# A change to a kernel

A Trainium2 kernel in raw Bass. Each change is traced through the code before it is run; then its result is given, and at the end why.

## The inputs

From the reference program:

~~~python
kernel_name = 'mk_perceiver_d4_seqx_r4_c803b6'
~~~

The reference program's inputs, by name, type and shape:

~~~text
x: float32 [2, 256, 256]
ctx_1024: float32 [2, 4096, 256]
L0_xattn_Wk: float32 [256, 256]
L0_xattn_Wv: float32 [256, 256]
L0_xattn_bv: float32 [256]
L0_xattn_Wq: float32 [256, 256]
L0_xattn_bq: float32 [256]
L0_xattn_Wo: float32 [256, 256]
L0_xattn_bo: float32 [256]
L0_attn_Wq: float32 [256, 256]
L0_attn_bq: float32 [256]
L0_attn_Wk: float32 [256, 256]
L0_attn_bk: float32 [256]
L0_attn_Wv: float32 [256, 256]
L0_attn_bv: float32 [256]
L0_attn_dist_emb: float32 [1023, 16]
L0_ffn_w_router: float32 [256, 8]
L0_ffn_w_up: float32 [7, 256, 1024]
L0_ffn_w_gate: float32 [7, 256, 1024]
L0_ffn_w_down: float32 [7, 1024, 256]
L0_ffn_ws_up: float32 [256, 1024]
L0_ffn_ws_gate: float32 [256, 1024]
L0_ffn_ws_down: float32 [1024, 256]
L1_xattn_ln_m_g: float32 [256]
L1_xattn_ln_m_b: float32 [256]
L1_xattn_ln_l_g: float32 [256]
L1_xattn_ln_l_b: float32 [256]
L1_xattn_Wq: float32 [256, 1024]
L1_xattn_Wkv: float32 [256, 2048]
L1_xattn_Wout: float32 [1024, 256]
L1_attn_Wq: float32 [256, 256]
L1_attn_Wk: float32 [256, 256]
L1_attn_Wv: float32 [256, 256]
L1_attn_Wo: float32 [256, 256]
L1_attn_Wbet: float32 [256, 16]
L1_attn_Wf: float32 [256, 16]
L1_attn_norm_w: float32 [256]
L1_ffn_Wg: float32 [256, 8]
L1_ffn_bg: float32 [8]
L1_ffn_W1: float32 [8, 256, 1024]
L1_ffn_b1: float32 [8, 1024]
L1_ffn_W2: float32 [8, 1024, 256]
L1_ffn_b2: float32 [8, 256]
L2_xattn_Wq: float32 [256, 256]
L2_xattn_bq: float32 [256]
L2_xattn_Wk: float32 [256, 256]
L2_xattn_bk: float32 [256]
L2_xattn_Wv: float32 [256, 256]
L2_xattn_bv: float32 [256]
L2_xattn_Wo: float32 [256, 256]
L2_xattn_bo: float32 [256]
L2_attn_ln1_g: float32 [256]
L2_attn_ln1_b: float32 [256]
L2_attn_Wqkv: float32 [256, 768]
L2_attn_bqkv: float32 [768]
L2_attn_Wo: float32 [256, 256]
L2_attn_bo: float32 [256]
L2_attn_ln2_g: float32 [256]
L2_attn_ln2_b: float32 [256]
L2_attn_W1: float32 [256, 1024]
L2_attn_b1: float32 [1024]
L2_attn_W2: float32 [1024, 256]
L2_attn_b2: float32 [256]
L2_ffn_expert_embeddings: float32 [8, 256]
L2_ffn_first_linear: float32 [8, 512, 256]
L2_ffn_second_linear: float32 [8, 256, 512]
L3_xattn_Wq: float32 [256, 256]
L3_xattn_bq: float32 [256]
L3_xattn_Wk: float32 [256, 256]
L3_xattn_bk: float32 [256]
L3_xattn_Wv: float32 [256, 256]
L3_xattn_bv: float32 [256]
L3_xattn_Wo: float32 [256, 256]
L3_xattn_bo: float32 [256]
L3_attn_W_in: float32 [1024, 256]
L3_attn_conv_w: float32 [512, 4]
L3_attn_conv_b: float32 [512]
L3_attn_W_x: float32 [96, 512]
L3_attn_W_dt: float32 [512, 64]
L3_attn_b_dt: float32 [512]
L3_attn_A_log: float32 [512, 16]
L3_attn_D_param: float32 [512]
L3_attn_W_out: float32 [256, 512]
L3_ffn_gate_w: float32 [16, 256]
L3_ffn_ws_in: float32 [256, 256]
L3_ffn_vs_in: float32 [256, 256]
L3_ffn_ws_out: float32 [256, 256]
L3_ffn_e_win: float32 [16, 256, 128]
L3_ffn_e_vin: float32 [16, 256, 128]
L3_ffn_e_wout: float32 [16, 128, 256]
~~~

## The kernel

This version passes the check below. Parts that the changes do not touch are left out, as marked.

~~~python
import itertools
from contextlib import ExitStack, contextmanager
import numpy as np
import concourse.bass as bass
from concourse import mybir
ALU = mybir.AluOpType
ACT = mybir.ActivationFunctionType
F32 = mybir.dt.float32
BF16 = mybir.dt.bfloat16
U32 = mybir.dt.uint32
AX = mybir.AxisListType.X
P = 128
B = 2
S = 256
D = 256
KC = D // P
# ... lines 17 to 19 left out
CTX = 4096
NH = 16
# ... lines 22 to 27 left out
        self.rows = self.all[0:ROOM], self.all[ROOM:2 * ROOM]
# ... lines 29 to 36 left out
        sems = [held.enter_context(nc.semaphore(n, num=row[i])) for i, n in enumerate(names)]
# ... lines 38 to 40 left out
            def _(pool):
                pool.drain()
        used = range(row[0], row[0] + len(names))
# ... lines 44 to 49 left out
        self.here, self.need = t.sem(name + "_here"), 16 * loads
class Tensors:
# ... lines 52 to 57 left out
    def sb(self, name, shape, dt=F32):
        return self.held.enter_context(self.nc.sbuf_tensor(name, shape, dt))
    def sem(self, name):
        return self.held.enter_context(self.nc.semaphore(name, num=next(NUMBERS["now"].lasting)))
    def ps(self, name, shape, dt=F32):
        return self.held.enter_context(self.nc.psum_tensor(name, shape, dt))
def keep_busy(nc, k, room, n):
    for _ in range(n):
# ... lines 66 to 80 left out
            def _(sp):
                sp.dma_start(gb[:, 0, :], gain).then_inc(load, 16)
                sp.dma_start(gb[:, 1, :], shift).then_inc(load, 16)
                if fetch is not None:
                    fetch(sp)
        elif fetch is not None:
            @block.sync
            def _(sp):
                fetch(sp)
# ... lines 90 to 143 left out
        def _(pe):
            turn_chunks(nc, k, pe, src, flip, chunks, turned, copied)
        @block.scalar
        def _(act):
            copy_chunks(nc, act, flip, dst, chunks, turned, copied)
# ... lines 149 to 169 left out
        here, loads = (load, 16 + 16 * (bias is not None)) if held is None else (held.here, held.need)
        if held is None:
            @block.sync
            def _(sp):
                sp.dma_start(wt[:, :, :], w).then_inc(load, 16)
                if bias is not None:
                    sp.dma_start(br[:, :], bias).then_inc(load, 16)
# ... lines 177 to 191 left out
        def _(act):
            copy_chunks(nc, act, flip, srcT, chunks, turned, copied)
# ... lines 194 to 207 left out
        here, loads = (load, 16 + 16 * (bias is not None)) if held is None else (held.here, held.need)
        if held is None:
            @block.sync
            def _(sp):
                sp.dma_start(wt[:, :, :], w).then_inc(load, 16)
                if bias is not None:
                    sp.dma_start(br[:, :], bias).then_inc(load, 16)
        @block.tensor
        def _(pe):
            pe.wait_ge(here, loads)
            for i in range(TT):
                for c in range(chunks):
                    m = nc.tensor.matmul(out[:, i, 0:D], srcT[:, c, i * P:(i + 1) * P], wt[:, c, :],
                                         start=(c == 0), stop=(c == chunks - 1))
                m.then_inc(mm, 1)
# ... lines 223 to 233 left out
def context_attention_one_head(nc, k, d):
    KT = CTX // P
    STEPS = KT // 2
    NB = CTX // 512
# ... lines 238 to 241 left out
    with Tensors(nc) as t:
# ... lines 243 to 247 left out
        V = t.sb("l0_values", [P, TT, D])
# ... lines 249 to 259 left out
        span = [slice(x * CTX // 4, (x + 1) * CTX // 4) for x in range(4)]
# ... lines 261 to 284 left out
                def _(sp):
                    fetch_more(sp)
# ... lines 287 to 298 left out
                def _(pool):
                    nc.gpsimd.memset(V1[:, :, D:D + 1], 1.0)
# ... lines 301 to 310 left out
                def _(dve):
                    for m in range(KC):
                        dve.wait_ge(ev, KC + m + 1)
                        nc.vector.tensor_copy(qkb[:, m, :], QK[:, m, :])
        names = "first_even first_odd casts peaks peak_read diag rows row_in seeded scored exps averaged divided normed stat var root rooted norm turned copied stored0 stored1".split()
        with Tensors(nc) as u, stage(nc, *["l0_" + n for n in names]) as (block, *sems):
            (first_even, first_odd, casts, peaks, peak_read, diag, rows, row_in, seeded, scored, exps, averaged, divided, normed, stat, var, root, rooted, norm, turned, copied,
             stored0, stored1) = sems
            stored = (stored0, stored1)
            pk = u.sb("l0_pk", [P, B, QT, NB])
# ... lines 321 to 556 left out
            def _(act):
                act.wait_ge(vo_mm, 1)
                nc.scalar.copy(wvo[:, :, :], pvo[:, 0, :, :]).then_inc(vo_copied, 1)
                for c in range(KC):
                    act.wait_ge(turned, c + 1)
                    nc.scalar.copy(OT[:, c, :], flip[:, c, :]).then_inc(copied, 1)
# ... lines 563 to 572 left out
def linear_T(nc, k, srcT, dstT, w, name, bias=None, out_chunks=KC, in_chunks=KC):
    with Tensors(nc) as t, stage(nc, name + "_load", name + "_mm", name + "_ev") as (block, load, mm, ev):
# ... lines 575 to 579 left out
        def _(sp):
            sp.dma_start(wt[:, :, :], w).then_inc(load, 16)
            if bias is not None:
                sp.dma_start(bt[:, :], bias).then_inc(load, 16)
# ... lines 584 to 594 left out
        def _(act):
            act.wait_ge(load, loads)
            for m in range(out_chunks):
# ... lines 598 to 600 left out
                else:
                    nc.scalar.copy(dstT[:, m, :], ps[:, m % 2, :]).then_inc(ev, 1)
def layer0_cross(nc, k, d):
    context_attention_one_head(nc, k, d)
HD16, HD64 = 16, 64
# ... lines 606 to 610 left out
class NarrowContext:
    LAYERS = ("L2x", "L3x")
    CHUNK, CRING, SRING = 512, 4, 3
    NCH, PER = CTX // CHUNK, CHUNK // P
    PIECES = list(itertools.product(range(B), range(2), range(CTX // 512)))
    SEMS = "c_here0 c_here1 c_here2 c_here3 mm read1 read2 read3 v_mm v_ev part1 part2 out0 out1 out2 v_out0 v_out1 v_out2".split()
    def __init__(self, nc, k, d, t):
        self.nc, self.k, self.d = nc, k, d
        self.w = t.sb("n_w", [P, len(self.LAYERS), 2, KC, D])
        self.bias = t.sb("n_b", [P, len(self.LAYERS), KC])
        self.w_here = t.sem("n_w_here0"), t.sem("n_w_here1")
        k.keys, k.values = {}, {}
        for pre in self.LAYERS:
            k.keys[pre] = nc.dram_tensor(pre + "_key_parts", (B, KC, 3, P, CTX), BF16, kind="Internal").ap()
            k.values[pre] = nc.dram_tensor(pre + "_values", (B, P, CTX // P, NH * (HD16 + 1)), F32, kind="Internal").ap()
    def room(self, t):
        self.cT = t.sb("n_cT", [P, self.CRING, KC, self.CHUNK])
        self.kst = t.sb("n_kst", [P, self.SRING, KC, 3, self.CHUNK], BF16)
        self.vst = t.sb("n_vst", [P, self.SRING, self.PER, NH, HD16 + 1])
        self.psk = t.ps("n_psk", [P, 4, 512])
        self.psv = t.ps("n_psv", [P, 2, 512])
    def load_weights(self, sp):
# ... lines 633 to 643 stand in the diff
        return sum(b for b, _, _ in mine[:q])
    class Share:
        turns = TILES + 2
        @staticmethod
        def load(sp, q):
            b, l, j = mine[q]
            if q >= CRING:
                sp.wait_ge(mm, KC * (q - CRING + 1))
                if with_values(q - CRING + 1):
                    sp.wait_ge(v_mm, PER // 2 * with_values(q - CRING + 1))
            sp.dma_start(cx.cT[:, q % CRING, :, :], d["ctxT"][b][:, :, j * CHUNK:(j + 1) * CHUNK]).then_inc(c_here[q % CRING], 16)
        @staticmethod
        def begin(sp):
# ... lines 657 to 676 stand in the diff
                if s < N:
                    sp.wait_ge(outs[s], 16 * KC * len(range(s, N, SRING)))
                if s < with_values(N):
                    sp.wait_ge(v_outs[s], 16 * len(range(s, with_values(N), SRING)))
        @staticmethod
        def products(pe, weights=()):
            def keys(n):
                q, m = divmod(n, KC)
                l = mine[q][1]
                if weights and m == 0 and (q == 0 or l != mine[q - 1][1]):
                    pe.wait_ge(weights[l], 32)
                if m == 0:
                    pe.wait_ge(c_here[q % CRING], 16 * (q // CRING + 1))
                if n >= 4:
                    pe.wait_ge(read3, n - 3)
                for c in range(KC):
                    i = nc.tensor.matmul(cx.psk[:, n % 4, :], cx.w[:, l, 0, c, m * P:(m + 1) * P], cx.cT[:, q % CRING, c, :],
                                         start=(c == 0), stop=(c == KC - 1), skip_group_check=True)
                i.then_inc(mm, 1)
            def values(n):
                q, r = divmod(n, PER // 2)
                l = mine[q][1]
                y = PER // 2 * with_values(q) + r
                if y >= 2:
                    pe.wait_ge(v_ev, y - 1)
# ... lines 702 to 722 left out
        def reads(act, n):
            def read(n, part):
                q, m = divmod(n, KC)
                act.wait_ge((mm, part1, part2)[part], n + 1)
                nc.scalar.activation(cx.kst[:, q % SRING, m, part, :], cx.psk[:, n % 4, :], ACT.Identity,
                                     bias=cx.bias[:, mine[q][1], m:m + 1]).then_inc((read1, read2, read3)[part], 1)
# ... lines 729 to 745 left out
def narrow_attention(nc, k, d, pre, KPd, Vd, OT):
    hd, UH, NU, VW, RING = HD16, 4, 4, HD16 + 1, 4
    STEPS = CTX // P
    SCALE = float(hd) ** -0.5
    UNITS = B * NU
    NJ = CTX // 512
# ... lines 752 to 754 left out
    CHUNK, CRING, SRING = 512, 4, 3
    NCH, PER = CTX // CHUNK, CHUNK // P
# ... lines 757 to 762 left out
    with Tensors(nc) as u, stage(nc, *[pre + "_" + n for n in names]) as (block, *sems):
        (w_here, wv_here, q_mm, q_act, part1, part2, sel_mm, sel_in, masked, masked_more, scratch_out, qs_in, kh_in0, kh_in1, ks_in0, ks_in1, v_in0, v_in1, cleared,
         ones_rows, ones_in, c_here0, c_here1, c_here2, c_here3, v_mm, v_ev, v_out0, v_out1, v_out2, turn, turn_read, wide, wide_read, peak, scored, exps, averaged, o_copied, chain) = sems
        kh_in, ks_in, v_in, c_here, v_outs = (kh_in0, kh_in1), (ks_in0, ks_in1), (v_in0, v_in1), (c_here0, c_here1, c_here2, c_here3), (v_out0, v_out1, v_out2)
# ... lines 767 to 771 left out
        vst = u.sb(pre + "_vvst", [P, SRING, PER, NH, VW])
# ... lines 773 to 776 left out
        qp = u.sb(pre + "_qp", [P, 3, KC, T], BF16)
# ... lines 778 to 781 left out
        V = u.sb(pre + "_V", [P, 2, STEPS, UH * VW])
        pk = u.sb(pre + "_pk", [P, 2, UH * QT, NJ])
# ... lines 784 to 800 left out
        def _(sp):
            def stack(n, which=range(3)):
                b, c, half = where(n)
# ... lines 804 to 808 left out
            def values(n):
                b, x = divmod(n, NU)
                sp.dma_start(V[:, n % 2, :, :], Vd[b][:, :, x * UH * VW:(x + 1) * UH * VW]).then_inc(v_in[n % 2], 16)
            def leading(n):
                b, c, half = where(n)
# ... lines 814 to 864 left out
        def _(pe):
# ... lines 866 to 886 left out
            def products(n, first, last):
# ... lines 888 to 1040 left out
        def _(dve):
            links, taken = [0], [0]
            def link(i):
                links[0] += 1
                i.then_inc(chain, 1)
                dve.wait_ge(chain, links[0])
# ... lines 1047 to 1138 left out
def latent_attention(nc, k, d, pre, OT):
    hd, RING, GROUPS = HD64, 6, B * 4
    UNITS = KC * GROUPS
    KT = (CTX + S) // P
    STEPS = KT // 2
    NBLK = CTX // 512
    SLOTS = STEPS
    ALL = STEPS * UNITS
    PAIRS, TILES = ALL // 2, SLOTS * GROUPS
    KLEAD, VLEAD, VRING, BRING = 12, 9, SLOTS + 4, 3
# ... lines 1149 to 1153 left out
    with Tensors(nc) as u_, stage(nc, *[pre + "_" + n for n in names]) as (block, *sems):
# ... lines 1155 to 1158 left out
        V = u_.sb(pre + "_V", [P, VRING, 2, 4, hd])
        K = u_.sb(pre + "_K", [P, KC, CTX])
        KL = u_.sb(pre + "_KL", [P, 2, KC, S])
        Kb = u_.sb(pre + "_Kb", [P, BRING, 512], BF16)
        w = u_.sb(pre + "_w", [P, 2, 3, KC, D])
        Q = u_.sb(pre + "_Q", [P, 2, KC, S])
        Qb = u_.sb(pre + "_Qb", [P, 2, KC, S], BF16)
        pk = u_.sb(pre + "_pk", [P, KC, QT, 2, NBLK + 1])
# ... lines 1167 to 1506 left out
            def link(i):
                links[0] += 1
                i.then_inc(chain, 1)
                dve.wait_ge(chain, links[0])
# ... lines 1511 to 1605 left out
def experts(nc, k, pieces, name, n_experts, chunks, body, kind, weights, b1=None):
    gated = kind == "swiglu"
    NIN = 2 if gated else 1
    PW = 2 * (NIN * KC * P + D)
    PIECES = body * chunks // 2
    STEPS = body * chunks
# ... lines 1612 to 1633 left out
            def _(sp):
                if b1 is not None:
                    sp.dma_start(bt[:, :], b1[it]).then_inc(w_here, 16)
                for p in range(PIECES):
                    sp.dma_start(wt[:, p, :], pieces[it * PIECES + p]).then_inc(loads[p], 16)
            @block.gpsimd
            def _(pool):
                nc.gpsimd.tensor_copy(wi[:, :, :], weights[:, :, bass.ds(it * body, body)]).then_inc(w_here, 1)
# ... lines 1642 to 1709 left out
def route(nc, k, d, name, E, kind, W, capacity=0, pos=None, loaded=None, held=None):
# ... lines 1711 to 1722 left out
        kp = t.sb(name + "_kp", [P, TT, 2, E])
        at = t.sb(name + "_at", [P, TT, 2, E])
# ... lines 1725 to 1728 left out
        here, LOADS = (loaded.here, loaded.loads) if K2 else (held.here, held.need)
# ... lines 1730 to 1761 left out
            def link(i):
                links[0] += 1
                i.then_inc(chain, 1)
                dve.wait_ge(chain, links[0])
# ... lines 1766 to 1838 left out
    E, CH, MT, RING = 8, 8, 10, 3
    PER = CH // 2
# ... lines 1841 to 1856 left out
            def _(pe):
                keep_busy(nc, k, spare[:, :], 8)
            @block.vector
            def _(dve):
                nc.vector.memset(zeros[:, :], 0.0).then_inc(zeroed, 1)
# ... lines 1862 to 1873 left out
        with stage(nc, *[name + "_" + n for n in names]) as (block, *sems):
# ... lines 1875 to 2052 left out
                def link(i):
                    links[0] += 1
                    i.then_inc(chain, 1)
                    dve.wait_ge(chain, links[0])
# ... lines 2057 to 2125 left out
    loaded.bg = t.sb(name + "_bg", [P, E])
    loaded.here = t.sem(name + "_here")
# ... lines 2128 to 2135 left out
def layer1_ff(nc, k, d):
    E, CH, CAP = 8, 8, -(-12 * T * 2 // 80)
    CW, TAIL = 160, 32
    RING, PER = 6, CH // 2
    PW = 2 * (KC * P + D)
    GROUPS = ((0, 3), (3, 6), (6, 8))
    KT = E + 2
    name = "f1e"
    with Tensors(nc) as t:
        W = t.sb("f1_W", [P, TT, E])
# ... lines 2146 to 2158 left out
            def _(sp):
                loaded.issue(sp)
                sp.dma_start(bt[:, :], d["f1_b1"]).then_inc(small, 16)
                sp.dma_start(iota[:, :], d["slot_iota"]).then_inc(small, 16)
                load_expert(sp, 0)
# ... lines 2164 to 2166 left out
        with stage(nc, *[name + "_" + n for n in names]) as (block, *sems):
# ... lines 2168 to 2344 left out
def layer2_ff(nc, k, d):
    E, CH, CAP = 8, 4, T // 8
    PER, PW, KT = CH // 2, 2 * (KC * P + D), E // 2
    name = "f2e"
    with Tensors(nc) as t:
        W = t.sb("f2_W", [P, TT, E])
# ... lines 2351 to 2361 left out
            def _(sp):
                loaded.issue(sp)
                sp.dma_start(iota[:, :], d["slot_iota"][:, 0:CAP]).then_inc(small, 16)
                load_expert(sp, 0)
# ... lines 2366 to 2368 left out
        with stage(nc, *[name + "_" + n for n in names]) as (block, *sems):
# ... lines 2370 to 2380 left out
            def _(sp):
                for e in range(1, E):
                    load_expert(sp, e)
            @block.gpsimd
            def _(pool):
                pool.wait_ge(marked, 1)
                nc.gpsimd.tensor_tensor(GW[:, :, :, :], G[:, :, :, :], W[:, :, :].unsqueeze(3).broadcast_to([P, TT, E, CAP]),
                                        ALU.mult).then_inc(weighted, 1)
# ... lines 2389 to 2477 left out
        W = t.sb("f3_W", [P, TT, 18])
# ... lines 2479 to 2482 left out
        e, _, h = ins[0].shape
# ... lines 2484 to 2518 left out
    held.loads = q_load, k_load, v_load = [t.sem(pre + "_" + n + "_load") for n in "qkv"]
# ... lines 2520 to 2528 left out
def latent_projections(nc, k, d, pre, held, qT, kT, V, fetch=None):
# ... lines 2530 to 2537 left out
            def _(sp):
                fetch(sp)
# ... lines 2540 to 2554 left out
        def _(act):
            for n, dst in enumerate((qT, kT)):
                act.wait_ge(loads[n], 32)
                for m in range(KC):
                    act.wait_ge(qk_mm, n * KC + m + 1)
                    nc.scalar.activation(dst[:, m, :], psT[:, n * KC + m, :], ACT.Identity, bias=bqk[:, n, m:m + 1])
        @block.vector
        def _(dve):
            nc.vector.memset(V[:, :, D:D + HD16], 0.0)
            dve.wait_ge(v_load, 32)
            for i in range(TT):
                dve.wait_ge(v_mm, i + 1)
                nc.vector.tensor_tensor(V[:, i, 0:D], psv[:, i, 0:D], bv[:, :], ALU.add)
# ... lines 2568 to 2576 left out
def self_attention(nc, k, d, pre, held, qT, kT, V, O, relative):
    hd, HPC, RW = HD16, P // HD16, 3 * P
    N = B * NH
# ... lines 2580 to 2588 left out
    with Tensors(nc) as u:
        names = "masked scaled_keys rel_dve rel_act rel out0 out1 out2 out3 add0 add1 add2 add3 add4 add5 add6 add7 scored summed peak expd turned pT_done av evicted flipped chain scaled added".split()
        with stage(nc, *[pre + "_" + n for n in names]) as (block, *sems):
# ... lines 2592 to 2605 left out
            if relative:
                kz = u.sb(pre + "_kz", [P, MR, S])
                keys = u.sb(pre + "_keys", [P, KC, T])
# ... lines 2609 to 2612 left out
            else:
                keys = kT
# ... lines 2615 to 2619 left out
            def _(sp):
                if not relative:
                    return
                def store(n):
                    sp.wait_ge((rel_act, rel_dve)[n % 2], 4 * (n // 2 + 1))
                    sp.dma_start(scratch[n % NH].rearrange("x p w -> p x w"), rows[:, n % 4, :, :]).then_inc(outs[n % 4], 16)
                def shifted(n):
# ... lines 2627 to 2630 left out
                    at = scratch[n % NH]
# ... lines 2632 to 2658 left out
            def _(pe):
# ... lines 2660 to 2687 left out
                def products(p, x):
# ... lines 2689 to 2756 left out
            def _(dve):
                links = [0]
                def link(i):
                    links[0] += 1
                    i.then_inc(chain, 1)
                    dve.wait_ge(chain, links[0])
# ... lines 2763 to 2778 left out
                def normalize(f):
                    b, _, c, _ = where(4 * f)
                    first = 4 * f % HPC // 2
# ... lines 2782 to 2851 left out
def layer0_self(nc, k, d):
    k.rel_scratch = nc.dram_tensor("offset_rows", (NH, 4, P, 3 * P), F32, kind="Internal").ap()
    with Tensors(nc) as t:
# ... lines 2855 to 2859 left out
        V = t.sb("s0_V", [P, TT, D + HD16])
# ... lines 2861 to 2865 left out
        def _(dve):
            nc.vector.tensor_tensor(dst[:, :, :], dst[:, :, :], src[:, :, :], ALU.add)
# ... lines 2868 to 2876 left out
def rotate(nc, k, held, both, name):
    with Tensors(nc) as t, stage(nc, name + "_mm", name + "_a", name + "_b") as (block, mm, ca, cb):
        load, rot, tab = held.here, held.rot, held.tab
        tmp = t.sb(name + "_tmp", [P, 2, KC, T])
# ... lines 2881 to 2883 left out
        def _(pe):
            pe.wait_ge(load, 32)
            for n, xT in enumerate(both):
                for c in range(KC):
                    nc.tensor.matmul(ps[:, n, c, :], rot[:, :], xT[:, c, :], start=True, stop=True).then_inc(mm, 1)
            keep_busy(nc, k, spare[:, :], 16)
# ... lines 2890 to 2901 left out
def layer2_self(nc, k, d):
    with Tensors(nc) as t:
# ... lines 2904 to 2906 left out
            def _(dve):
                nc.vector.tensor_copy(X0[:, :, :], k.X[:, :, :])
        W = t.sb("s2_W", [P, TT, 1])
        b2 = t.sb("s2_b2", [P, D])
        b2_load = t.sem("s2_b2_load")
        with Tensors(nc) as u:
            weights = latent_weights(u, d, "s2")
            tables = attention_tables(u, d, "s2", False)
            turns = rotation_ahead(u, d, "s2r")
# ... lines 2916 to 2926 left out
            V = u.sb("s2_V", [P, TT, D + HD16])
# ... lines 2928 to 2935 left out
            def _(dve):
                nc.vector.memset(W[:, :, :], 1.0)
                dve.wait_ge(b2_load, 16)
                nc.vector.tensor_tensor(X0[:, :, :], X0[:, :, :], b2[:, :].unsqueeze(1).broadcast_to([P, TT, D]), ALU.add)
        experts(nc, k, d["s2_pieces"], "s2e", 1, 8, 1, "gelu_erf", W, b1=d["s2_b1"])
        add_to(nc, k.X, X0, "s2a")
def self_layouts(a, i, rows, cols, spread):
# ... lines 2943 to 2972 left out
    a["rope_swap"] = swap
    inv = (1.0 / 10000.0 ** (np.arange(0, HD16, 2, dtype=np.float32) / HD16)).astype(np.float32)
    fr = np.arange(S, dtype=np.float32)[:, None] * inv[None, :]
    emb = np.concatenate([fr, fr], -1).astype(np.float32)
    tab = np.stack([np.cos(emb), np.sin(emb)]).astype(np.float32).transpose(2, 0, 1)
    a["rope_tables"] = np.ascontiguousarray(np.tile(tab, (P // HD16, 1, B)))
VL = 4
VH = HD16 // VL
# ... lines 2981 to 3027 stand in the diff
        @block.gpsimd
        def _(pool):
            nc.gpsimd.memset(H[:, :, :, :], 0.0).then_inc(zeroed, 1)
# ... lines 3031 to 3051 stand in the diff
            link(nc.vector.memset(G[:, :, :, :], 0.0))
            diagonal = E[:, :, :, :].rearrange("p c t s -> p c (t s)")[:, :, 1:C8 * (C8 + 1):C8 + 2]
            link(nc.vector.memset(diagonal, 1.0))
            dve.wait_ge(load, 64)
# ... lines 3056 to 3159 stand in the diff
            nc.vector.memset(state_of(0), 0.0).then_inc(zero, 1)
            dve.wait_ge(zero, 1)
            for c in range(NB):
                rows_here(dve, c)
                if c >= 1:
                    dve.wait_ge(state, c)
                nc.vector.tensor_tensor(pu[:, c % UR, :, 0:C8 + 1, 0:HD16], rows[:, c, :, 0:HD16].unsqueeze(1).broadcast_to([P, VL, C8 + 1, HD16]),
                                        state_of(c).unsqueeze(2).broadcast_to([P, VL, C8 + 1, HD16]), ALU.mult).then_inc(chain, 1)
                if c >= 2:
                    outputs(c - 2)
                dve.wait_ge(chain, 2 * c + 1)
                dve.wait_ge(own_in, c + 1)
                nc.vector.reduce_sum(updates_of(c), pu[:, c % UR, :, 0:C8, :], AX).then_inc(update, 1)
                dve.wait_ge(update, c + 1)
                nc.vector.tensor_tensor(pu[:, c % UR, :, C8 + 1:2 * C8 + 1, 0:HD16], rows[:, c, 0:C8, WK].unsqueeze(1).broadcast_to([P, VL, C8, HD16]),
                                        updates_of(c).unsqueeze(3).broadcast_to([P, VL, C8, HD16]), ALU.mult).then_inc(chain, 1)
                dve.wait_ge(chain, 2 * c + 2)
# ... lines 3177 to 3193 stand in the diff
    with Tensors(nc) as t:
        oA = t.sb("d_oA", [P, S, VL])
        w = t.sb("d_w", [P, 3, KC, D])
        wg = t.sb("d_wg", [P, KC, 2 * HD16])
        nw = t.sb("g_nw", [P, D])
        load, nw_load = t.sem("d_load"), t.sem("g_load")
        cx = NarrowContext(nc, k, d, t)
        wo = projection_ahead(t, "dp", d, "d_wo")
        def fetch(sp):
            sp.dma_start(w[:, :, :, :], d["d_w3"]).then_inc(load, 16)
            sp.dma_start(wg[:, :, :], d["d_wg"]).then_inc(load, 16)
        layer_norm(nc, k, k.X, k.N, "dn", k.NT, fetch=fetch)
        with Tensors(nc) as u, stage(nc, "d_mm", "d_gmm", "d_silu", "d_sq", "d_root", "d_gate", "d_ready", "d_vready", "d_out") as (
                block, mm, gmm, silu, sq, root, gate, ready, vready, stored):
# ... lines 3208 to 3211 left out
            nrm = u.sb("d_nrm", [P, TT, NH])
# ... lines 3213 to 3216 left out
            def _(sp):
# ... lines 3218 to 3220 left out
                def store(n, src, i):
                    b, part = divmod(i, QT)
                    sp.dma_start(heads[n, b][:, part * P:(part + 1) * P, :].rearrange("h p e -> p h e"),
                                 src[:, i, :].rearrange("p (h e) -> p h e", h=NH)).then_inc(stored, 16)
# ... lines 3225 to 3230 left out
                for n in range(2):
                    sp.dma_start(gates[n].rearrange("b h s -> h b s"), g[n * NH:(n + 1) * NH, :].rearrange("h (b s) -> h b s", b=B)).then_inc(stored, 16)
# ... lines 3233 to 3235 left out
                sp.wait_ge(stored, 16 * (2 + 3 * TT))
# ... lines 3237 to 3262 left out
            def _(dve):
# ... lines 3264 to 3267 left out
                nc.vector.tensor_scalar(g[:, :], g[:, :], k.twos[0:2 * NH, 0:1], None, ALU.mult).then_inc(gate, 1)
# ... lines 3269 to 3271 left out
                nc.vector.reduce_sum(nrm[:, :, :], ss[:, :, :].rearrange("p i (h e) -> p i h e", h=NH), AX).then_inc(sq, 1)
                dve.wait_ge(sq, 2)
                nc.vector.tensor_scalar(nrm[:, :, :], nrm[:, :, :], 1e-12, None, ALU.add).then_inc(sq, 1)
                dve.wait_ge(root, 1)
                nc.vector.reciprocal(nrm[:, :, :], nrm[:, :, :]).then_inc(root, 1)
                dve.wait_ge(root, 2)
                for i in range(TT):
                    m = nc.vector.tensor_tensor(kk[:, i, :].rearrange("p (h e) -> p h e", h=NH), kk[:, i, :].rearrange("p (h e) -> p h e", h=NH),
                                                nrm[:, i, :].unsqueeze(2).broadcast_to([P, NH, HD16]), ALU.mult)
                m.then_inc(ready, 1)
        packed = nc.dram_tensor("delta_packed", (B, NH, S // C8 * (C8 + 1), ROW), F32, kind="Internal").ap()
# ... lines 3283 to 3291 stand in the diff
            ms = u.sb("g_ms", [P, TT, NH])
            ps = u.ps("g_ps", [P, QT, VL, P])
            spare = u.ps("g_spare", [P, P])
            @block.tensor
            def _(pe):
                for i in range(QT):
                    for x in range(VL):
                        m = nc.tensor.transpose(ps[:, i, x, :], oA[:, i * P:(i + 1) * P, x], k.ident[:, :])
                    m.then_inc(turned, 1)
                keep_busy(nc, k, spare[:, :], 20)
            @block.vector
            def _(dve):
                links = [0]
                def link(i):
                    links[0] += 1
                    i.then_inc(chain, 1)
                    dve.wait_ge(chain, links[0])
                for i in range(QT):
                    dve.wait_ge(turned, i + 1)
                    for b in range(B):
                        for x in range(VL):
                            m = nc.vector.tensor_copy(O[:, b * QT + i, :].rearrange("p (h y x) -> p h y x", h=NH, y=VH)[:, :, :, x],
# ... lines 3314 to 3326 left out
            def _(act):
                act.wait_ge(root, 1)
                nc.scalar.activation(ms[:, :, :], ms[:, :, :], ACT.Sqrt).then_inc(root, 1)
        project_tokens(nc, k, O, None, "dp", held=wo)
def layer3_self(nc, k, d):
# ... lines 3332 to 3335 left out
    with Tensors(nc) as t:
# ... lines 3337 to 3363 left out
            def _(sp):
                sp.dma_start(wx[:, :, :], d["m_wx"]).then_inc(dt_load, 16)
                sp.dma_start(wdt[:, :], d["m_wdt"]).then_inc(dt_load, 16)
                wo.issue(sp)
# ... lines 3368 to 3407 left out
        with Tensors(nc) as u, stage(nc, "n_mm", "n_ev", "n_dmm", "n_pre", "n_exp", "n_chain", "n_turned", "n_c_out") as (
# ... lines 3409 to 3452 left out
            def _(dve):
                links = [0]
                def link(i):
                    links[0] += 1
                    i.then_inc(chain, 1)
                    dve.wait_ge(chain, links[0])
# ... lines 3459 to 3476 left out
        with Tensors(nc) as u, stage(nc, "o_zero", "o_dx", "o_turned", "o_copied_dve", "o_copied_act", "o_scaled", "o_abar", "o_bu", "o_scan", "o_prod",
# ... lines 3478 to 3533 left out
            def _(act):
# ... lines 3535 to 3560 left out
                for hf in range(2):
                    half = slice(2 * hf * P, 2 * (hf + 1) * P)
# ... lines 3563 to 3573 left out
            def _(dve):
# ... lines 3575 to 3595 left out
                for hf in range(2):
                    half = slice(2 * hf * P, 2 * (hf + 1) * P)
# ... lines 3598 to 3629 left out
        k.X = t.sb("X", [P, TT, D])
        k.N = t.sb("N", [P, TT, D])
# ... lines 3632 to 3640 left out
            def _(sp):
                sp.dma_start(k.X[:, :, :], d["x"]).then_inc(load, 16)
                sp.dma_start(k.ident[:, :], d["ident"]).then_inc(load, 16)
                sp.dma_start(k.iota[:, :], d["iota16"]).then_inc(load, 16)
                sp.dma_start(k.twos[:, :], d["twos"]).then_inc(load, 16)
                sp.wait_ge(load, 64)
            @block.gpsimd
            def _(pool):
                nc.gpsimd.memset(k.onesb[:, :], 1.0)
                nc.gpsimd.memset(k.ones[:, :], 1.0)
            @block.vector
            def _(dve):
                dve.wait_ge(load, 64)
                nc.vector.tensor_scalar(k.less[:, :], k.ident[:, :], -1.0, None, ALU.mult)
# ... lines 3655 to 3659 left out
            def _(sp):
                sp.dma_start(out.rearrange("b (i p) f -> p (b i) f", p=P), k.X[:, :, :]).then_inc(stored, 16)
                sp.wait_ge(stored, 16)
# ... lines 3663 to 3696 left out
~~~

## The check

Each version is built for the chip and then run in the instruction-level simulator with its race detector on. The run must end, and the outputs must be finite and agree with the reference within bounds. A version can fail by a data race, a semaphore race, a deadlock, NaN or inf, wrong values, a read of memory that it has not written, or a refusal by the build. The simulator fills memory that was never written with NaN and refuses most reads of bytes that still belong to an earlier tile.

## Change 1, to the kernel above

~~~diff
--- before.py
+++ after.py
@@ -633,11 +633,11 @@
         for l, pre in enumerate(self.LAYERS):
             sp.dma_start(self.bias[:, l, :], self.d[pre + "_b2"][0][:, 1, :]).then_inc(self.w_here[l], 16)
             sp.dma_start(self.w[:, l, :, :, :], self.d[pre + "_w3"][0][:, 1:3]).then_inc(self.w_here[l], 16)
-def context_share(nc, k, d, cx, first, last, sems):
+def context_share(nc, k, d, cx, sems):
     (c_here0, c_here1, c_here2, c_here3, mm, read1, read2, read3, v_mm, v_ev, part1, part2, out0, out1, out2, v_out0, v_out1, v_out2) = sems
     c_here, outs, v_outs = (c_here0, c_here1, c_here2, c_here3), (out0, out1, out2), (v_out0, v_out1, v_out2)
     CRING, SRING, CHUNK, PER = cx.CRING, cx.SRING, cx.CHUNK, cx.PER
-    mine = cx.PIECES[first:last]
+    mine = cx.PIECES
     N = len(mine)
     TILES = KC * N
     def with_values(q):
@@ -657,20 +657,19 @@
             for q in range(1, min(CRING, N)):
                 Share.load(sp, q)
         @staticmethod
-        def transfers(sp):
-            for q in range(N):
-                b, l, j = mine[q]
-                for m in range(KC):
-                    sp.wait_ge(read3, KC * q + m + 1)
-                    sp.dma_start(k.keys[cx.LAYERS[l]][b, m][:, :, j * CHUNK:(j + 1) * CHUNK].rearrange("x p n -> p x n"),
-                                 cx.kst[:, q % SRING, m, :, :]).then_inc(outs[q % SRING], 16)
-                if b == 1:
-                    y = with_values(q)
-                    sp.wait_ge(v_ev, PER // 2 * (y + 1))
-                    sp.dma_start(k.values[cx.LAYERS[l]][b][:, j * PER:(j + 1) * PER, :],
-                                 cx.vst[:, y % SRING, :, :, :].rearrange("p t h e -> p t (h e)")).then_inc(v_outs[y % SRING], 16)
-                if q + CRING < N:
-                    Share.load(sp, q + CRING)
+        def transfer(sp, q):
+            b, l, j = mine[q]
+            for m in range(KC):
+                sp.wait_ge(read3, KC * q + m + 1)
+                sp.dma_start(k.keys[cx.LAYERS[l]][b, m][:, :, j * CHUNK:(j + 1) * CHUNK].rearrange("x p n -> p x n"),
+                             cx.kst[:, q % SRING, m, :, :]).then_inc(outs[q % SRING], 16)
+            if b == 1:
+                y = with_values(q)
+                sp.wait_ge(v_ev, PER // 2 * (y + 1))
+                sp.dma_start(k.values[cx.LAYERS[l]][b][:, j * PER:(j + 1) * PER, :],
+                             cx.vst[:, y % SRING, :, :, :].rearrange("p t h e -> p t (h e)")).then_inc(v_outs[y % SRING], 16)
+            if q + CRING < N:
+                Share.load(sp, q + CRING)
         @staticmethod
         def end(sp):
             for s in range(SRING):
@@ -2981,47 +2980,101 @@
 C8 = 8
 GROUP = 64
 ROW = 3 * HD16 + C8
-def delta_blocks(nc, k, d, heads, gates, packed, own, cx, last):
-    NB = GROUP // C8
-    NG = S // GROUP
-    with Tensors(nc) as t, stage(nc, "b_load", "b_zero", "b_chain", "b_prod", "b_used", "b_done", "b_out", *["bn_" + n for n in cx.SEMS]) as (
-            block, load, zeroed, chain, prod, used, done, stored, *shared):
-        share = context_share(nc, k, d, cx, 0, last, shared)
-        qkv = t.sb("b_qkv", [P, 3, NB, C8, HD16])
-        ga = t.sb("b_gates", [P, 2, NB, C8])
-        E = t.sb("b_E", [P, NB, C8, C8 + 1])
-        bg = t.sb("b_bg", [P, NB, C8])
-        G = t.sb("b_G", [P, NB, C8, C8])
-        H = t.sb("b_H", [P, NB, C8, C8])
-        X = t.sb("b_X", [P, NB, C8, 2 * HD16])
-        kp = t.sb("b_kp", [P, NB, C8, HD16])
-        qp = t.sb("b_qp", [P, C8, NB, C8, HD16])
-        tmp = t.sb("b_tmp", [P, NB, C8, 2 * HD16])
-        pk = t.sb("b_packed", [P, NB, C8 + 1, ROW])
-        ow = t.sb("b_own", [P, VH, NB, C8, VL])
+def delta_rule(nc, k, d, heads, gates, packed, own, oA, cx):
+    NB, NG, GB = S // C8, S // GROUP, GROUP // C8
+    WQ = slice(HD16, 2 * HD16)
+    WA = slice(2 * HD16, 2 * HD16 + C8)
+    WK = slice(2 * HD16 + C8, 3 * HD16 + C8)
+    WQA = slice(HD16, 2 * HD16 + C8)
+    HALF = (HD16 + C8) // 2
+    UR, FEW = 8, 2
+    STORED_BEHIND, COPY_TURN, OWN_TURN = 12, 13, 28
+    names = ("load linked zeroed made used done stored0 stored1 rows_first rows0 rows1 rows2 rows3 zero chain own_in update state half prod out").split()
+    with Tensors(nc) as t, stage(nc, *["e_" + n for n in names], *["en_" + n for n in cx.SEMS]) as (
+            block, load, linked, zeroed, made, used, done, stored0, stored1, rows_first, rows0, rows1, rows2, rows3,
+            zero, chain, own_in, update, state, half, prod, out, *shared):
+        rows_in = (rows0, rows1, rows2, rows3)
+        share = context_share(nc, k, d, cx, shared)
+        rows = t.sb("e_rows", [P, NB, C8 + 1, ROW])
+        u0 = t.sb("e_u0", [P, S, VL])
+        hist = t.sb("e_hist", [P, NB + 1, VL, HD16 + C8])
+        pu = t.sb("e_pu", [P, UR, VL, 2 * C8 + 1, HD16 + 1])
+        po = t.sb("e_po", [P, 3, C8, VL, HD16 + C8])
+        below = rows[:, :, :, :].rearrange("p c t e -> p (c t e)")
+        beside = pu[:, :, :, :, :].rearrange("p u v t e -> p (u v t e)")
+        at = [0]
+        def home(size, shape, **sizes):
+            at[0] += size
+            return below[:, at[0] - size:at[0]].rearrange(shape, **sizes)
+        qkv = home(3 * GB * C8 * HD16, "p (n c t e) -> p n c t e", n=3, c=GB, t=C8)
+        ga = home(2 * GB * C8, "p (n c t) -> p n c t", n=2, c=GB)
+        E = home(GB * C8 * (C8 + 1), "p (c t s) -> p c t s", c=GB, t=C8)
+        bg = home(GB * C8, "p (c t) -> p c t", c=GB)
+        G = home(GB * C8 * C8, "p (c t s) -> p c t s", c=GB, t=C8)
+        H = home(GB * C8 * C8, "p (c t s) -> p c t s", c=GB, t=C8)
+        X = home(GB * C8 * 2 * HD16, "p (c t e) -> p c t e", c=GB, t=C8)
+        kp = home(GB * C8 * HD16, "p (c t e) -> p c t e", c=GB, t=C8)
+        tmp = home(GB * C8 * 2 * HD16, "p (c t e) -> p c t e", c=GB, t=C8)
+        at[0] = max(at[0], (NB - GB) * (C8 + 1) * ROW - GROUP * HD16)
+        pk = home(GB * (C8 + 1) * ROW, "p (c t e) -> p c t e", c=GB, t=C8 + 1)
+        ow = home(VH * GB * C8 * VL, "p (x c t v) -> p x c t v", x=VH, c=GB, t=C8)
+        qp = beside[:, 0:C8 * GB * C8 * HD16].rearrange("p (s c t e) -> p s c t e", s=C8, c=GB, t=C8)
         Q, K, V = (qkv[:, n, :, :, :] for n in range(3))
         decay, beta = ga[:, 0, :, :], ga[:, 1, :, :]
-        WQ = slice(HD16, 2 * HD16)
-        WA = slice(2 * HD16, 2 * HD16 + C8)
-        WK = slice(2 * HD16 + C8, 3 * HD16 + C8)
         def by_group(v):
             return v.rearrange("b h (g s) e -> (b h g) (s e)", g=NG)
+        def tokens(c):
+            return slice(c * C8, (c + 1) * C8)
+        def state_of(c):
+            return hist[:, c, :, 0:HD16]
+        def updates_of(c):
+            return hist[:, c, :, HD16:HD16 + C8]
         @block.sync
         def _(sp):
+            def store(g, here):
+                sp.dma_start(packed[:, :, g * GB * (C8 + 1):(g + 1) * GB * (C8 + 1), :].rearrange("b h s e -> (b h) (s e)"),
+                             pk[g:NG * (B * NH - 1) + g + 1:NG].rearrange("p c t e -> p (c t e)")).then_inc(here, 16)
+                sp.dma_start(own[:, :, :, g * GROUP:(g + 1) * GROUP, :].rearrange("b h x s v -> (b h) x (s v)"),
+                             ow[g:NG * (B * NH - 1) + g + 1:NG].rearrange("p x c t v -> p x (c t v)")).then_inc(here, 16)
+            def rows_of(first, last, here):
+                span = slice(first * C8, last * C8)
+                W = (last - first) * (C8 + 1)
+                sp.dma_start(rows[:, first:last, :, :].rearrange("p c t e -> p (c t e)"),
+                             packed[:, :, first * (C8 + 1):last * (C8 + 1), :].rearrange("b h s e -> (b h) (s e)").unsqueeze(1).broadcast_to([B * NH, VH, W * ROW])).then_inc(here, 16)
+                sp.dma_start(u0[:, span, :].rearrange("p s v -> p (s v)"),
+                             own[:, :, :, span, :].rearrange("b h x s v -> (b h x) (s v)")).then_inc(here, 16)
             share.load(sp, 0)
             sp.dma_start(qkv[:, 1, :, :, :].rearrange("p c t e -> p (c t e)"), by_group(heads[1])).then_inc(load, 16)
             sp.dma_start(ga[:, :, :, :].rearrange("p n c t -> p n (c t)"), gates.rearrange("n b h (g s) -> (b h g) n s", g=NG)).then_inc(load, 16)
             for n in (2, 0):
                 sp.dma_start(qkv[:, n, :, :, :].rearrange("p c t e -> p (c t e)"), by_group(heads[n])).then_inc(load, 16)
             share.begin(sp)
-            share.transfers(sp)
+            for q in range(STORED_BEHIND):
+                share.transfer(sp, q)
             sp.wait_ge(done, 3)
-            sp.dma_start(packed.rearrange("b h (g s) e -> (b h g) (s e)", g=NG), pk[:, :, :, :].rearrange("p c t e -> p (c t e)")).then_inc(stored, 16)
-            for x in range(VH):
-                sp.dma_start(own[:, :, x].rearrange("b h (g s) v -> (b h) g (s v)", g=NG),
-                             ow[:, x, :, :, :].rearrange("p c t e -> p (c t e)")).then_inc(stored, 16)
+            store(0, stored0)
+            store(1, stored1)
+            sp.wait_ge(stored0, 32)
+            rows_of(0, FEW, rows_first)
+            rows_of(FEW, GB, rows0)
+            store(2, stored1)
+            store(3, stored1)
+            share.transfer(sp, STORED_BEHIND)
+            sp.wait_ge(stored1, 32 * (NG - 1))
+            for g in range(1, NG):
+                rows_of(g * GB, (g + 1) * GB, rows_in[g])
+                share.transfer(sp, STORED_BEHIND + g)
+            for q in range(STORED_BEHIND + NG, len(cx.PIECES)):
+                share.transfer(sp, q)
             share.end(sp)
-            sp.wait_ge(stored, 16 * (1 + VH))
+            sp.wait_ge(rows_first, 32)
+            for g in range(NG):
+                sp.wait_ge(rows_in[g], 32)
+        def rows_here(eng, c):
+            if c == 0:
+                eng.wait_ge(rows_first, 32)
+            elif c == FEW or c % GB == 0:
+                eng.wait_ge(rows_in[c // GB], 32)
         @block.tensor
         def _(pe):
             share.products(pe, cx.w_here)
@@ -3031,21 +3084,39 @@
             pool.wait_ge(load, 64)
             for s in range(C8):
                 nc.gpsimd.tensor_tensor(qp[:, s, :, s:C8, :], Q[:, :, s:C8, :],
-                                        K[:, :, s, :].unsqueeze(2).broadcast_to([P, NB, C8 - s, HD16]), ALU.mult).then_inc(prod, 1)
+                                        K[:, :, s, :].unsqueeze(2).broadcast_to([P, GB, C8 - s, HD16]), ALU.mult).then_inc(made, 1)
+            for c in range(NB):
+                pool.wait_ge(update, c + 1)
+                if c >= 3:
+                    pool.wait_ge(out, c - 2)
+                nc.gpsimd.tensor_tensor(po[:, c % 3, :, :, :], rows[:, c, 0:C8, WQA].unsqueeze(2).broadcast_to([P, C8, VL, HD16 + C8]),
+                                        hist[:, c, :, :].unsqueeze(1).broadcast_to([P, C8, VL, HD16 + C8]), ALU.mult).then_inc(half, 1)
+                pool.wait_ge(half, c + 1)
+                nc.gpsimd.tensor_tensor(po[:, c % 3, :, :, 0:HALF], po[:, c % 3, :, :, 0:HALF], po[:, c % 3, :, :, HALF:2 * HALF],
+                                        ALU.add).then_inc(prod, 1)
         @block.scalar
         def _(act):
+            def own_values(c):
+                rows_here(act, c)
+                if c >= UR:
+                    act.wait_ge(update, c - UR + 1)
+                nc.scalar.copy(pu[:, c % UR, :, 0:C8, HD16], u0[:, tokens(c), :].rearrange("p t v -> p v t")).then_inc(own_in, 1)
+            def owned(n):
+                return 0 if n < OWN_TURN else FEW if n == OWN_TURN else min(NB, max(UR, (n - OWN_TURN + 3) * 16 // 17))
             for n in range(share.turns):
-                if n == share.turns // 2:
+                if n == COPY_TURN:
                     act.wait_ge(zeroed, 3)
-                    nc.scalar.copy(pk[:, :, C8, 0:HD16], E[:, :, C8 - 1, 0].unsqueeze(2).broadcast_to([P, NB, HD16])).then_inc(done, 1)
+                    nc.scalar.copy(pk[:, :, C8, 0:HD16], E[:, :, C8 - 1, 0].unsqueeze(2).broadcast_to([P, GB, HD16])).then_inc(done, 1)
                 share.reads(act, n)
+                for c in range(owned(n - 1), owned(n)):
+                    own_values(c)
         @block.vector
         def _(dve):
             links = [0]
             def link(i):
                 links[0] += 1
-                i.then_inc(chain, 1)
-                dve.wait_ge(chain, links[0])
+                i.then_inc(linked, 1)
+                dve.wait_ge(linked, links[0])
             nc.vector.memset(cx.vst[:, :, :, :, HD16:HD16 + 1], 1.0)
             nc.vector.memset(E[:, :, :, :], 0.0)
             nc.vector.memset(pk[:, :, C8, HD16:ROW], 0.0)
@@ -3056,104 +3127,34 @@
             link(nc.vector.tensor_copy(E[:, :, 0, 0], decay[:, :, 0]))
             for s in range(1, C8):
                 link(nc.vector.tensor_tensor(E[:, :, s, 0:s + 1], E[:, :, s - 1, 0:s + 1],
-                                             decay[:, :, s].unsqueeze(2).broadcast_to([P, NB, s + 1]), ALU.mult))
+                                             decay[:, :, s].unsqueeze(2).broadcast_to([P, GB, s + 1]), ALU.mult))
             dve.wait_ge(zeroed, 1)
             nc.vector.tensor_tensor(bg[:, :, :], E[:, :, :, 0], beta, ALU.mult).then_inc(zeroed, 1)
             dve.wait_ge(zeroed, 2)
-            nc.vector.tensor_tensor(X[:, :, :, 0:HD16], K, bg[:, :, :].unsqueeze(3).broadcast_to([P, NB, C8, HD16]), ALU.mult).then_inc(zeroed, 1)
-            nc.vector.tensor_tensor(X[:, :, :, HD16:2 * HD16], V, beta.unsqueeze(3).broadcast_to([P, NB, C8, HD16]), ALU.mult)
-            nc.vector.tensor_tensor(pk[:, :, 0:C8, WQ], Q, E[:, :, :, 0].unsqueeze(3).broadcast_to([P, NB, C8, HD16]), ALU.mult)
-            nc.vector.tensor_tensor(pk[:, :, 0:C8, WK], K, E[:, :, C8 - 1, 1:C8 + 1].unsqueeze(3).broadcast_to([P, NB, C8, HD16]), ALU.mult)
+            nc.vector.tensor_tensor(X[:, :, :, 0:HD16], K, bg[:, :, :].unsqueeze(3).broadcast_to([P, GB, C8, HD16]), ALU.mult).then_inc(zeroed, 1)
+            nc.vector.tensor_tensor(X[:, :, :, HD16:2 * HD16], V, beta.unsqueeze(3).broadcast_to([P, GB, C8, HD16]), ALU.mult)
+            nc.vector.tensor_tensor(pk[:, :, 0:C8, WQ], Q, E[:, :, :, 0].unsqueeze(3).broadcast_to([P, GB, C8, HD16]), ALU.mult)
+            nc.vector.tensor_tensor(pk[:, :, 0:C8, WK], K, E[:, :, C8 - 1, 1:C8 + 1].unsqueeze(3).broadcast_to([P, GB, C8, HD16]), ALU.mult)
             for s in range(C8 - 1):
                 link(nc.vector.tensor_tensor(kp[:, :, s + 1:C8, :], K[:, :, s + 1:C8, :],
-                                             K[:, :, s, :].unsqueeze(2).broadcast_to([P, NB, C8 - 1 - s, HD16]), ALU.mult))
+                                             K[:, :, s, :].unsqueeze(2).broadcast_to([P, GB, C8 - 1 - s, HD16]), ALU.mult))
                 link(nc.vector.reduce_sum(G[:, :, s + 1:C8, s], kp[:, :, s + 1:C8, :], AX))
             link(nc.vector.tensor_tensor(G[:, :, :, :], G[:, :, :, :], E[:, :, :, 1:C8 + 1], ALU.mult))
-            link(nc.vector.tensor_tensor(G[:, :, :, :], G[:, :, :, :], beta.unsqueeze(3).broadcast_to([P, NB, C8, C8]), ALU.mult))
+            link(nc.vector.tensor_tensor(G[:, :, :, :], G[:, :, :, :], beta.unsqueeze(3).broadcast_to([P, GB, C8, C8]), ALU.mult))
             for s in range(C8 - 1):
                 rest = C8 - 1 - s
-                link(nc.vector.tensor_tensor(tmp[:, :, s + 1:C8, :], X[:, :, s, :].unsqueeze(2).broadcast_to([P, NB, rest, 2 * HD16]),
-                                             G[:, :, s + 1:C8, s].unsqueeze(3).broadcast_to([P, NB, rest, 2 * HD16]), ALU.mult))
+                link(nc.vector.tensor_tensor(tmp[:, :, s + 1:C8, :], X[:, :, s, :].unsqueeze(2).broadcast_to([P, GB, rest, 2 * HD16]),
+                                             G[:, :, s + 1:C8, s].unsqueeze(3).broadcast_to([P, GB, rest, 2 * HD16]), ALU.mult))
                 link(nc.vector.tensor_tensor(X[:, :, s + 1:C8, :], X[:, :, s + 1:C8, :], tmp[:, :, s + 1:C8, :], ALU.subtract))
             nc.vector.tensor_scalar(pk[:, :, 0:C8, 0:HD16], X[:, :, :, 0:HD16], -1.0, None, ALU.mult)
             for x in range(VH):
                 m = nc.vector.tensor_copy(ow[:, x, :, :, :], X[:, :, :, HD16 + x * VL:HD16 + (x + 1) * VL])
             m.then_inc(done, 1)
             for s in range(C8):
-                dve.wait_ge(prod, s + 1)
+                dve.wait_ge(made, s + 1)
                 nc.vector.reduce_sum(H[:, :, s:C8, s], qp[:, s, :, s:C8, :], AX).then_inc(used, 1)
             dve.wait_ge(used, C8)
             nc.vector.tensor_tensor(pk[:, :, 0:C8, WA], H[:, :, :, :], E[:, :, :, 1:C8 + 1], ALU.mult).then_inc(done, 1)
-def delta_chunks(nc, k, d, packed, own, oA, cx, first, last):
-    NB, NG, PB = S // C8, S // GROUP, GROUP // C8
-    WQA = slice(HD16, 2 * HD16 + C8)
-    HALF = (HD16 + C8) // 2
-    WK = slice(2 * HD16 + C8, 3 * HD16 + C8)
-    UR, FEW = 8, 2
-    with Tensors(nc) as t, stage(nc, "e_load", "e_load0", "e_load1", "e_load2", "e_load3", "e_zero", "e_chain", "e_own", "e_update", "e_state", "e_half", "e_prod", "e_out",
-                                    *["en_" + n for n in cx.SEMS]) as (
-            block, first_load, load0, load1, load2, load3, zero, chain, own_in, update, state, half, prod, out, *shared):
-        load = (load0, load1, load2, load3)
-        share = context_share(nc, k, d, cx, first, last, shared)
-        rows = t.sb("e_rows", [P, NB, C8 + 1, ROW])
-        u0 = t.sb("e_u0", [P, S, VL])
-        hist = t.sb("e_hist", [P, NB + 1, VL, HD16 + C8])
-        pu = t.sb("e_pu", [P, UR, VL, 2 * C8 + 1, HD16 + 1])
-        po = t.sb("e_po", [P, 3, C8, VL, HD16 + C8])
-        def tokens(c):
-            return slice(c * C8, (c + 1) * C8)
-        def state_of(c):
-            return hist[:, c, :, 0:HD16]
-        def updates_of(c):
-            return hist[:, c, :, HD16:HD16 + C8]
-        @block.sync
-        def _(sp):
-            def rows_of(first, last, here):
-                span = slice(first * C8, last * C8)
-                W = (last - first) * (C8 + 1)
-                sp.dma_start(rows[:, first:last, :, :].rearrange("p c t e -> p (c t e)"),
-                             packed[:, :, first * (C8 + 1):last * (C8 + 1), :].rearrange("b h s e -> (b h) (s e)").unsqueeze(1).broadcast_to([B * NH, VH, W * ROW])).then_inc(here, 16)
-                sp.dma_start(u0[:, span, :].rearrange("p s v -> p (s v)"),
-                             own[:, :, :, span, :].rearrange("b h x s v -> (b h x) (s v)")).then_inc(here, 16)
-            rows_of(0, FEW, first_load)
-            share.load(sp, 0)
-            rows_of(FEW, PB, load[0])
-            share.begin(sp)
-            for g in range(1, NG):
-                rows_of(g * PB, (g + 1) * PB, load[g])
-            share.transfers(sp)
-            share.end(sp)
-            sp.wait_ge(first_load, 32)
-            for g in range(NG):
-                sp.wait_ge(load[g], 32)
-        def rows_here(eng, c):
-            if c == 0:
-                eng.wait_ge(first_load, 32)
-            elif c == FEW or c % PB == 0:
-                eng.wait_ge(load[c // PB], 32)
-        @block.tensor
-        def _(pe):
-            share.products(pe)
-        @block.scalar
-        def _(act):
-            def own_values(c):
-                rows_here(act, c)
-                if c >= UR:
-                    act.wait_ge(update, c - UR + 1)
-                nc.scalar.copy(pu[:, c % UR, :, 0:C8, HD16], u0[:, tokens(c), :].rearrange("p t v -> p v t")).then_inc(own_in, 1)
-            for c in range(FEW):
-                own_values(c)
-            share.reads(act, 0)
-            for c in range(FEW, UR):
-                own_values(c)
-            ahead = UR // 2
-            for n in range(share.turns):
-                if n >= 1:
-                    share.reads(act, n)
-                for c in range(max(UR, n * NB // share.turns + ahead), min(NB, (n + 1) * NB // share.turns + ahead)):
-                    own_values(c)
-        @block.vector
-        def _(dve):
             def outputs(c):
                 dve.wait_ge(prod, c + 1)
                 nc.vector.reduce_sum(oA[:, tokens(c), :], po[:, c % 3, :, :, 0:HALF], AX).then_inc(out, 1)
@@ -3177,17 +3178,6 @@
                 nc.vector.reduce_sum(state_of(c + 1), pu[:, c % UR, :, C8:2 * C8 + 1, 0:HD16].rearrange("p v x e -> p v e x"), AX).then_inc(state, 1)
             outputs(NB - 2)
             outputs(NB - 1)
-        @block.gpsimd
-        def _(pool):
-            for c in range(NB):
-                pool.wait_ge(update, c + 1)
-                if c >= 3:
-                    pool.wait_ge(out, c - 2)
-                nc.gpsimd.tensor_tensor(po[:, c % 3, :, :, :], rows[:, c, 0:C8, WQA].unsqueeze(2).broadcast_to([P, C8, VL, HD16 + C8]),
-                                        hist[:, c, :, :].unsqueeze(1).broadcast_to([P, C8, VL, HD16 + C8]), ALU.mult).then_inc(half, 1)
-                pool.wait_ge(half, c + 1)
-                nc.gpsimd.tensor_tensor(po[:, c % 3, :, :, 0:HALF], po[:, c % 3, :, :, 0:HALF], po[:, c % 3, :, :, HALF:2 * HALF],
-                                        ALU.add).then_inc(prod, 1)
 def layer1_self(nc, k, d):
     heads = nc.dram_tensor("delta_heads", (3, B, NH, S, HD16), F32, kind="Internal").ap()
     gates = nc.dram_tensor("delta_gates", (2, B, NH, S), F32, kind="Internal").ap()
@@ -3283,9 +3273,7 @@
         own = nc.dram_tensor("delta_own", (B, NH, VH, S, VL), F32, kind="Internal").ap()
         with Tensors(nc) as u:
             cx.room(u)
-            FIRST = 12
-            delta_blocks(nc, k, d, heads, gates, packed, own, cx, FIRST)
-            delta_chunks(nc, k, d, packed, own, oA, cx, FIRST, len(cx.PIECES))
+            delta_rule(nc, k, d, heads, gates, packed, own, oA, cx)
         O = t.sb("d_O", [P, TT, D])
         with Tensors(nc) as u, stage(nc, "g_turned", "g_copied", "g_chain", "g_root") as (block, turned, copied, chain, root):
             sqr = u.sb("g_sq", [P, TT, D])
~~~

### Trace

1. Hunks in order.
 - `context_share` loses `first, last`; `mine = cx.PIECES`, so N changes.
 - `transfers` becomes `transfer(sp, q)`, one trip of the old loop.
 - `delta_blocks` and `delta_chunks` merge into `delta_rule`: one stage, 21 + 18 semaphores, the tensors `e_rows, e_u0, e_hist, e_pu, e_po`, and views laid over `rows` and `pu`.
 - The sync queue gets `store`, `rows_of` and interleaved transfers.
 - Pool gets the `made` loop followed by the `po` loop; Activation gets `COPY_TURN` and `owned`; DVE gets `linked` and `made`, then the recurrence.
 - The separate pool block goes, and `layer1_self` calls `delta_rule`.

2. Do the names and counts agree? `names` holds load to rows3 (13) and zero to out (8), 21 in all, and the unpacking lists the same 21 in the same order. With the 18 of `cx.SEMS` the stage takes 39. ROOM is left out, but `narrow_attention` unpacks 40 in one stage, so 39 fits a row. `WQ`, `WA`, `WK`, `WQA`, `HALF`, `GB` and `rows_here` are defined ahead of use.

3. Space. The five real tensors have the shapes that `delta_chunks` already had, and the `b_` tensors are gone. No growth.

4. Layout of the views, in fp32 elements of `below` (32·9·56 = 16128). qkv 0–3072, ga to 3200, E to 3776, bg to 3840, G to 4352, H to 4864, X to 6912, kp to 7936, tmp to 9984. Then `max(9984, 24*504 - 1024)` = 11072; pk runs 11072–15104 and ow 15104–16128, ending exactly at the end. qp needs 8·8·8·16 = 8192 of `pu`'s 8·4·17·17 = 9248. Nothing runs out of bounds, and the views do not overlap each other.

5. Is a view overwritten by rows while still needed? Group g covers 4032g to 4032(g+1). `rows_of(0, FEW)` writes 0–1008 and `rows_of(FEW, GB)` 1008–4032: qkv, ga, E, bg and the start of G. Before them stands `sp.wait_ge(done, 3)`. The three increments are Activation's copy, the last `ow` copy and the final `WA` product. That product follows `dve.wait_ge(used, C8)`, and each `used` follows `made`, so pool has finished with Q and K. DVE's unmarked readers of K, V and E lie earlier on DVE, which the Trainium skill's TensorE page calls strict FIFO. Activation's read of E is one of the three. All readers are done.

6. And pk and ow? `store(0)` to `store(3)` read 11072–16128, which groups 2 and 3 (8064–16128) overwrite. Group 0's loads end at 4032, so the stores still in flight are not touched. Groups 1 to 3 come after `sp.wait_ge(stored1, 32 * (NG - 1))`: stores 1, 2, 3 put two DMAs each on stored1, 6·16 = 96, the complete total. stored0 had already reached its full 32. No partial count is used, so the skill's DMA page warning about shared semaphores does not bite.

7. Shapes of the stores. Partition is (b h g) = 4·(bh)+g. The slice `pk[g:NG * (B * NH - 1) + g + 1:NG]` for g=0 is 0:125:4, for g=3 is 3:128:4, 32 partitions each. Source [32, 4032]; destination packed rows 72g to 72g+72 times 56 = 4032. ow gives [32, 4, 256], own gives 64·4 = 256. The step of four rows is in dim 0; the one-row rule on the skill's SBUF page is worded for compute engines, and the DMA page's rule is that partitions come from dim 0. Legal on that reading, though the skill does not state a stepped dim 0 outright.

8. Are DRAM bytes read after they are written? `rows_of(0..8)` reads packed rows 0–72 and own tokens 0–64, both from `store(0)`, after stored0 = 32. Groups 1–3 follow stored1 = 96. Ordered.

9. pu under qp. Activation's first write follows `rows_first` ≥ 32, hence done = 3, hence all reads of qp. DVE's first write also follows `rows_here(dve, 0)`. The reduces read `0:C8, :` (products plus column 16 from `own_values`, behind `own_in`) and `C8:2*C8+1, 0:HD16`, all written that trip. No leftover qp is read.

10. Does the sync queue hang against Activation? N = 32, TILES = 64, turns = 66. Lines 729 to 745 are left out; with turns = TILES + 2 and three parts, read3 of tile n appears at turn n+2. Transfers 0–11 need read3 = 24, turn 25. `done` needs Activation's copy at turn 13, which waits for `zeroed` 3 from pool and DVE; neither needs Activation before that. So done = 3 arrives, and rows_first and rows0 are issued before transfer(12). Activation first waits for rows_first after turn 28's reads. Turn 28 is q = 14: its load comes in transfer(10), and its kst slot was freed by transfer(11). Both precede the rows.

11. Later turns. owned(28) = 2; owned(29) = max(8, 64//17 = 3) = 8, c = 2 waits rows0, already issued. Turn 30 is q = 15, needing load 15 (transfer 11) and slot of q = 12 (transfer 12, read3 ≥ 26, turn 27). owned first reaches 9 at turn 35 (160//17): c = 8 waits rows1 and update ≥ 1; rows1 is issued after transfer(12) and stored1. c = 16 is reached at turn 44, c = 24 at turn 52; rows3 is issued before transfer(15), which needs turn 33. At turn 59, 544//17 = 32, so all 32 run. Transfers cover 0–11, 12, 13–15, 16–31, each once.

12. Can the recurrence stall Activation for ever? `own_values(c)` waits update ≥ c-7; DVE's update c-8 needs own_in ≤ c-7, already given, plus rows. DVE's `outputs(c - 2)` needs prod c-1, pool needs update c-1 and out c-4, all earlier trips. Nothing on DVE or pool waits directly on a semaphore of the share; the rows and `own_in`, which come behind share work, arrive in the order of steps 10 and 11. No cycle.

13. vst: DVE's `memset` of the ones column has no semaphore of its own, and the old stage boundary before any b = 1 piece is gone. Is the transfer ordered after it? The first b = 1 piece is q = 16, and its transfer follows `sp.wait_ge(done, 3)`, whose DVE increments come after the memset on that engine. Activation writes the other columns. Closed.

14. Semaphore reuse: links now count `linked`, the recurrence `chain` with 2c+1 and 2c+2; zeroed has pool's 1 before DVE's 2 and 3, each gated by a wait. PE now waits `weights[l]` ≥ 32 at q = 0, 8, 16, 24 on a persistent value. `Share.end` uses N = 32: outs 11, 11, 10 pieces, matching the transfers.

15. Weighing. No fault was found. The riskiest access is `rows_of` for groups 2 and 3 writing over pk and ow, closed by `sp.wait_ge(stored1, 32 * (NG - 1))` with the earlier stored0 wait; next is group 0 over qkv, closed by `sp.wait_ge(done, 3)`. Residual doubt lies in the partition-stepped DMA source and the unseen share lines. The forecast is a pass.

Verdict before the run: it passes the check (chance of passing: 87 in 100).

### Result

The version passed the check. It also gave the right result on a Trainium2 chip.

## Why change 1 passed

A near version failed with a data race:

~~~text
RaceCondition: Single-core race (core 0)
WRITE(e_rows) without proper synchronization with prior op READ(e_rows) which is DVE instruction #1396, but this WRITE is only synchronized with DVE instructions through #1375.
Prior Instruction I-19399 : DVE TensorTensor wait:S[e_linked]>=27 out=[dt.float32@e_rows_set+4896:[[16128, 128], [256, 8], [1, 224]]] in=[dt.float32@e_rows_set+4896:[[16128, 128], [256, 8], [1, 224]], dt.float32@e_rows_set+7968:[[16128, 128], [256, 8], [1, 224]]] op=AluOpType.subtract  update:S[e_linked]++1
[cut]
~~~

From that version to this one:

~~~diff
--- before.py
+++ after.py
@@ -3016,6 +3016,5 @@
         kp = home(GB * C8 * HD16, "p (c t e) -> p c t e", c=GB, t=C8)
         tmp = home(GB * C8 * 2 * HD16, "p (c t e) -> p c t e", c=GB, t=C8)
-        at[0] = 2 * GB * (C8 + 1) * ROW
-        assert at[0] >= 3 * GB * C8 * HD16 + 3 * GB * C8 + GB * C8 * (C8 + 1) + 2 * GB * C8 * C8
+        at[0] = max(at[0], (NB - GB) * (C8 + 1) * ROW - GROUP * HD16)
         pk = home(GB * (C8 + 1) * ROW, "p (c t e) -> p c t e", c=GB, t=C8 + 1)
         ow = home(VH * GB * C8 * VL, "p (x c t v) -> p x c t v", x=VH, c=GB, t=C8)
~~~

The easiest place to break is the set of views laid by hand over `e_rows`, where only `home` keeps their bytes apart. `tmp` ends at element 9984; `at[0] = max(at[0], (NB - GB) * (C8 + 1) * ROW - GROUP * HD16)` gives max(9984, 12096 - 1024) = 11072, so `pk` spans 11072 to 15104 and `ow` ends at 16128.

The near version set `at[0] = 2 * GB * (C8 + 1) * ROW` = 8064, inside `tmp` (7936 to 9984). DVE #1396 is the s = 0 subtract: its operands start at X + 32 (4896) and tmp + 32 (7968). The message, cut here, does not show the writer; it is likely Activation's copy into `pk[:, :, C8, 0:HD16]`, released by `act.wait_ge(zeroed, 3)`. Counting back from #1396 over the subtract's product, two G products, fourteen kp/reduce instructions and three products, #1375 is the product into `X[:, :, :, 0:HD16]` that makes `zeroed` 3, which matches "only synchronized with DVE instructions through #1375". At 8064 that copy's first write, 8512 to 8528, falls within the subtract's read of 8480 to 8704. At 11072 no `tmp` byte is shared.

The rule, from the message, is that a write must be ordered after an earlier read of the same bytes. Reloading `rows` over the views is ordered by `done` ≥ 3, `stored0` ≥ 32 and `stored1` ≥ 96.

The trace in hindsight. The forecast was right. Step 4 decided it: it laid out every view and found `pk` clear of `tmp`, the overlap that the near version had. Steps 5, 6 and 9 close the reloads by `done`, `stored0` and `stored1`. Steps 10, 11 and 13 lean on the left-out lines of `reads` for the turn at which `read3` rises and for which engine writes the other columns of `vst`. Step 15 names the `rows_of` writes as the riskiest access; the near run shows that the placing of `pk` was a nearer danger. The pass settles the two open doubts of step 15 for this version: the partition-stepped source of `store` and the unseen share lines. The result also reports a right chip run.

To carry over. When scratch tensors become hand-placed views over one buffer, compute every view's start and end and check that two views share bytes only where a wait or an explicit drain orders their last read or write before the next write, on other engines too.
